# A change to a kernel

A Trainium2 kernel in raw Bass for eight cores. Each change is traced through the code before it is run; then its result is given, and at the end why.

## The inputs

From the reference program:

~~~python
kernel_name = 'mk_seq_postln_d1_jaxref_4096_18357c'
def setup_inputs(seed: int = 0):
    np.random.seed(seed)
    _w = jnp.asarray
    def _L0_attn_setup():
        import jax, jax.numpy as jnp
        import numpy as np
        NUM_HEADS = 32
        NUM_KV_HEADS = 8
        HEAD_DIM = 128
        HIDDEN = 4096
        BLOCK_SIZE = 16
        NUM_BLOCKS = 512
        BLOCKS_PER_REQ = 256
        B, S = (1, 2048)
        ROPE_BASE = 10000.0
        def _rope_cos_sin(seq_len, dim, dtype):
            inv_freq = 1.0 / ROPE_BASE ** (jnp.arange(0, dim, 2, dtype=jnp.float32) / dim)
            t = jnp.arange(seq_len, dtype=jnp.float32)
            freqs = jnp.outer(t, inv_freq)
            emb = jnp.concatenate([freqs, freqs], -1)
            return (jnp.cos(emb).astype(dtype), jnp.sin(emb).astype(dtype))
        def _rotate_half(x):
            d = x.shape[-1] // 2
            return jnp.concatenate([-x[..., d:], x[..., :d]], axis=-1)
        key = jax.random.key(seed)
        ks = jax.random.split(key, 6)
        sc = 0.02
        return {'hidden_states': jax.random.normal(ks[0], (B, S, HIDDEN), jnp.float32), 'k_cache': jax.random.normal(ks[1], (NUM_BLOCKS, NUM_KV_HEADS, BLOCK_SIZE, HEAD_DIM), jnp.float32), 'v_cache': jax.random.normal(ks[2], (NUM_BLOCKS, NUM_KV_HEADS, BLOCK_SIZE, HEAD_DIM), jnp.float32), 'Wq': jax.random.normal(ks[3], (HIDDEN, HIDDEN), jnp.float32) * sc, 'Wo': jax.random.normal(ks[4], (HIDDEN, HIDDEN), jnp.float32) * sc, 'block_table': jax.random.randint(ks[5], (BLOCKS_PER_REQ,), 0, NUM_BLOCKS, jnp.int32)}
    _L0_attn_in = _L0_attn_setup()
    def _L0_ffn_setup():
        import jax, jax.numpy as jnp
        import numpy as np
        UNITS = 4096
        INPUT_SIZE = 4096
        COMPRESSED = INPUT_SIZE * UNITS // 8
        key = jax.random.key(seed)
        k1, k2 = jax.random.split(key)
        x = jax.random.normal(k1, (2, 4096, INPUT_SIZE), dtype=jnp.float32)
        kernel = jax.random.randint(k2, (COMPRESSED,), -1, 2, dtype=jnp.int32).astype(jnp.int8)
        return {'x': x, 'kernel': kernel}
    _L0_ffn_in = _L0_ffn_setup()
    _d = {
        "L0_attn_hidden_states": _L0_attn_in["hidden_states"],
        "L0_attn_k_cache": _L0_attn_in["k_cache"],
        "L0_attn_v_cache": _L0_attn_in["v_cache"],
        "L0_attn_Wq": _L0_attn_in["Wq"],
        "L0_attn_Wo": _L0_attn_in["Wo"],
        "L0_attn_block_table": _L0_attn_in["block_table"],
        "L0_ffn_kernel": _L0_ffn_in["kernel"],
    }
    _x0 = _d["L0_attn_hidden_states"]
    _d["L0_attn_hidden_states"] = jax.random.normal(jax.random.fold_in(jax.random.key(seed), 1), (4, 4096, 4096), dtype=_x0.dtype)
    del _x0
    return _d
~~~

## The kernel

This version passes the check below. Lines that stand in the diff are not repeated here, as marked.

~~~python
import contextlib
import numpy as np
import ml_dtypes
import concourse.bass as bass
import concourse.mybir as mybir
from concourse.bass import IndirectOffsetOnAxis
from concourse.bass_utils import run_bass_kernel_spmd
F32 = mybir.dt.float32
BF16 = mybir.dt.bfloat16
I32 = mybir.dt.int32
I8 = mybir.dt.int8
AF = mybir.ActivationFunctionType
ALU = mybir.AluOpType
NCORES = 8
T = 2048
D = 4096
NH = 32
HD = 128
NKV = 8
NBLK, BS, NSEL = 512, 16, 256
HT = T // 2
NSTEP = 16
NU = 32
UNITS = NSTEP * 4 * NU
NROW = T // 128
NG = 4
NOB = 16
SCALE = float(np.float32(1.0) / np.float32(np.sqrt(np.float32(128.0))))
CSHIFT = 10.0
EPS = 1e-5
SEQ = 4096
_NC_CACHE = None
def _host_tables(core):
    inv_freq = (np.float32(1.0) /
                np.power(np.float32(10000.0),
                         np.arange(0, HD, 2, dtype=np.float32) / np.float32(HD)))
    t = np.arange(SEQ, dtype=np.float32)
    freqs = np.outer(t, inv_freq).astype(np.float32)
    emb = np.concatenate([freqs, freqs], -1)
    cos = np.cos(emb).astype(np.float32)
    sin = np.sin(emb).astype(np.float32)
    off = (core % 2) * T
    cosT = np.ascontiguousarray(cos[off:off + T].T)
    sinT = np.ascontiguousarray(sin[off:off + T].T)
    sinT[64:] = -sinT[64:]
# ... lines 46 to 66 stand in the diff
STAGED = {}
_seen = [0, 0]
for _it, _k in ITEM.items():
    _seen[_k % 2] += 32 if _it[0] == "k" else 16
# ... lines 71 to 104 stand in the diff
    return 24 + 4 * ((row - 12) // 2) + 2 * second + row % 2 + 1
class _Mem:
    pass
SEMS = (
    "d_const", "d_stg0", "d_stg1", "d_tr0", "d_tr1", "d_v0", "d_v1", "d_cs",
    "d_wst0", "d_wst1", "d_wl0", "d_wl1", "d_wos", "d_wb0", "d_wb1", "d_cx0", "d_cx1",
    "d_ct0", "d_ct1", "d_ct2", "d_ct3", "d_z0", "d_z1", "d_xs0", "d_xs1", "d_y0", "d_y1",
# ... lines 112 to 118 stand in the diff
def sync_program(e, m):
    def slot(it):
        return m.stg[ITEM[it] % 2]
    def transpose(it, out):
        e.wait_ge(m.d_stg[ITEM[it] % 2], STAGED[it])
        e.dma_start(out=out, in_=slot(it), transpose=True).then_inc(m.d_tr[ITEM[it] % 2], 16)
    def x_block(i):
        if i == 8:
            e.wait_ge(m.p_a, 64)
        o = (i % 8) * 128
        transpose(("x", i), m.xT.rearrange("p (c t) -> p c t", t=HT)[:, :, o:o + 128])
    def wq_block(n):
        if n >= 2:
            e.wait_ge(m.p_a, 2 * n - 2)
            e.wait_ge(m.d_wst[n % 2], 16 * min(n // 2, 16))
        if n < 32:
            transpose(("wq", n), m.wqT[n % 2].rearrange("p (c o) -> p c o", o=128))
        else:
            e.dma_start(out=m.wqT[n % 2], in_=m.wqTs[n - 32, :, :]).then_inc(m.d_wl[n % 2], 16)
    def wq_store(n):
        e.wait_ge(m.d_tr[ITEM["wq", n] % 2], _moved(("wq", n)))
# ... lines 140 to 146 stand in the diff
            e.wait_ge(m.d_wos, 16 * i)
        transpose(("wo", i), m.wor.rearrange("p (c o) -> p c o", o=128))
    def wo_store(i):
        e.wait_ge(m.d_tr[ITEM["wo", i] % 2], _moved(("wo", i)))
        e.dma_start(out=m.woTs[i, :, :], in_=m.wor).then_inc(m.d_wos, 16)
    def cx_store(hd):
        s, h = divmod(hd, 4)
        head = (s % 8) * 4 + h
        t0 = (s // 8) * HT
        e.wait_ge(m.g_cx, hd + 1)
        e.dma_start(out=m.ctx_s[head, :, t0:t0 + HT], in_=m.ctxn[hd % 2]
                    ).then_inc(m.d_cx[hd % 2], 16)
    def tables(half):
        if half:
            e.wait_ge(m.v_ro, 64)
        t0 = half * HT
        e.dma_start(out=m.cos, in_=m.cos_in[:, t0:t0 + HT]).then_inc(m.d_cs, 16)
        e.dma_start(out=m.sin, in_=m.sin_in[:, t0:t0 + HT]).then_inc(m.d_cs, 16)
    def wo_load(blk):
        if blk < 2:
            e.wait_ge(m.p_a, 128)
        else:
            e.wait_ge(m.p_w, 4 * (blk - 1))
        if blk < NOB:
            e.wait_ge(m.d_wos, 16 * (2 * blk + 2))
        b = blk % NOB
        for h in range(2):
            e.dma_start(out=m.woT[blk % 2][:, h * 4096:(h + 1) * 4096],
                        in_=m.woTs[2 * b + h, :, :]).then_inc(m.d_wb[blk % 2], 16)
    def cx_load(row):
        g, r = divmod(row, 4)
        if g:
            e.wait_ge(m.p_w, ((g - 1) * NOB + NOB - 1) * 4 + r + 1)
        for k in range(2):
            e.wait_ge(m.d_cx[k], 16 * (16 if row < 8 else 32))
        e.dma_start(out=m.ctxT[r].rearrange("p (h t) -> p h t", t=128),
                    in_=m.ctx_s[:, :, row * 128:(row + 1) * 128].rearrange("h d t -> d h t")
                    ).then_inc(m.d_ct[r], 16)
    def x_load(row):
# ... lines 186 to 192 stand in the diff
                    ).then_inc(m.d_z[row % 2], 16)
    def xs_transpose(row):
        e.wait_ge(m.v_fold, row + 1)
        if row >= 2:
            e.wait_ge(m.p_f, 2 * (row - 2) + 2)
        e.dma_start(out=m.xsT[row % 2].rearrange("p (c t) -> p c t", t=128),
                    in_=m.xsb[row % 2], transpose=True).then_inc(m.d_xs[row % 2], 16)
    def y_store(row):
        e.wait_ge(m.v_y, row + 1)
        e.dma_start(out=m.y_out[row * 128:(row + 1) * 128, :], in_=m.z[row % 2]
                    ).then_inc(m.d_y[row % 2], 16)
    e.dma_start(out=m.idx[:, :], in_=m.bt_in.rearrange("(b p) -> p b", p=128),
                allow_slow_non_contiguous=True).then_inc(m.d_const, 16)
    e.dma_start(out=m.ones[:, :], in_=m.ones_c).then_inc(m.d_const, 16)
    e.dma_start(out=m.konst[:, :], in_=m.konst_c).then_inc(m.d_const, 16)
    tables(0)
    for i in range(4):
        x_block(i)
# ... lines 211 to 250 stand in the diff
            for row in range(4):
                cx_load(row)
    wo_store(31)
    cx_store(63)
    for g in range(NG):
        for b in range(NOB):
            if g and b % 3 == 1 and b < 12:
                xs_transpose((g - 1) * 4 + b // 3)
            if g and b % 3 == 1 and 4 <= b <= 13:
                y_store((g - 1) * 4 + b // 3 - 1)
            if b == 14:
                x_load(g * 4)
            if g and b in (2, 5, 8):
                x_load((g - 1) * 4 + b // 3 + 1)
            if g * NOB + b + 2 < NG * NOB:
                wo_load(g * NOB + b + 2)
            if b == NOB - 1 and g + 1 < NG:
                for r in range(4):
                    cx_load((g + 1) * 4 + r)
    for row in (12, 14):
        if row == 14:
            x_load(14)
        x_load(row + 1)
        xs_transpose(row)
        xs_transpose(row + 1)
        y_store(row)
        y_store(row + 1)
    e.wait_ge(m.d_y[0], 16 * 8)
    e.wait_ge(m.d_y[1], 16 * 8)
def gpsimd_program(e, m):
    def stage(it):
        k = ITEM[it]
        kind, i = it
        if k >= 2:
            e.wait_ge(m.d_tr[k % 2], 16 * (k // 2))
        if kind != "k":
            src = {"x": m.x_in, "wq": m.wq_in, "wo": m.wo_in}[kind]
            e.dma_start(out=m.stg[k % 2], in_=src[i * 128:(i + 1) * 128, :]
                        ).then_inc(m.d_stg[k % 2], 16)
            return
        hk = i % NKV
        if i == 0:
            e.wait_ge(m.v_idx, 16)
        for b in range(2):
            e.indirect_dma_start(m.stg[k % 2][:, b * 2048:(b + 1) * 2048], None,
                                 m.kc_in.rearrange("b h r d -> (b h) (r d)"),
                                 IndirectOffsetOnAxis(m.idxh[:, b * 8 + hk:b * 8 + hk + 1], 0)
                                 ).then_inc(m.d_stg[k % 2], 16)
        if i >= 2:
            e.wait_ge(m.p_ctx, 128 * (i - 1))
        for b in range(2):
            e.indirect_dma_start(m.V[i % 2][:, b * 2048:(b + 1) * 2048], None,
                                 m.vc_in.rearrange("b h r d -> (b h) (r d)"),
# ... lines 304 to 344 stand in the diff
        e.dma_start(out=m.fw[:, c * 4096:(c + 1) * 4096],
                    in_=m.fk_in[c * 128:(c + 1) * 128, :]).then_inc(m.d_fk, 16)
def tensor_program(e, m):
    PA = m.PA
    in_bank = {6: None, 7: None}
    sums_in = {6: 0, 7: 0}
# ... lines 351 to 369 stand in the diff
            if sums_in[b]:
                e.wait_ge(m.v_rec, sums_in[b])
            in_bank[b] = a
        mm = e.matmul(bank(b), m.wqT[n % 2][:, c * 128:(c + 1) * 128],
                      m.xT[:, c * HT + tt * 512:c * HT + tt * 512 + 512],
                      start=(c == 0), stop=(c == 31))
# ... lines 376 to 394 stand in the diff
        hd, j = divmod(u, NU)
        if u % 128 == 0:
            e.wait_ge(m.d_v[s % 2], 32 * (s // 2 + 1))
        e.wait_ge(m.a_e, u + 1)
# ... lines 399 to 419 stand in the diff
        blk = g * NOB + b
        if w == 0:
            e.wait_ge(m.a_e, UNITS)
        if r == 0:
            e.wait_ge(m.d_wb[blk % 2], 32 * (blk // 2 + 1))
        if b == 0:
            e.wait_ge(m.d_ct[r], 16 * (g + 1))
        if w >= 4:
            e.wait_ge(m.v_w, w - 3)
        wo = m.woT[blk % 2].rearrange("p (h c o) -> p c h o", h=2, o=128)
        for c in range(NH):
            mm = e.matmul(bank(w % 4, 256), m.ctxT[r][:, c * 128:(c + 1) * 128], wo[:, c, :, :],
                          start=(c == 0), stop=(c == NH - 1))
        mm.then_inc(m.p_w, 1)
    def ffn(row, half):
        if half == 0:
            e.wait_ge(m.d_xs[row % 2], 16 * (row // 2 + 1))
            if row == 0:
                e.wait_ge(m.d_fk, 64)
                e.wait_ge(m.a_cx, 64)
                e.wait_ge(m.v_rec, 128)
        if row or half:
            e.wait_ge(m.v_f, 2 * row + half)
        xs = m.xsT[row % 2]
        for ic in range(4):
            for nn in range(4):
                o = ic * 4096 + half * 2048 + nn * 512
# ... lines 447 to 458 stand in the diff
        if j == 0 and hd:
            context(u - 1)
        elif j == 2:
            context(u - 2)
# ... lines 463 to 473 stand in the diff
            for r in range(4):
                out_tile(g, b, r)
                if g == 0 and b == 0 and r in (1, 2):
                    head_sums(63, r - 1)
                if g and b % 3 == 2 and b <= 11 and r == 1:
                    ffn((g - 1) * 4 + b // 3, 0)
                if g and b % 3 == 0 and 3 <= b <= 12 and r == 0:
                    ffn((g - 1) * 4 + b // 3 - 1, 1)
    for row in (12, 14):
        for k in range(2):
            ffn(row + k, 0)
            ffn(row + k, 1)
def scalar_program(e, m):
    PA = m.PA
    def evacuate(hd):
        e.wait_ge(m.p_ctx, NU * (hd + 1))
        if hd:
            e.wait_ge(m.g_cx, hd)
        e.copy(m.cxf, PA[:, 2048:3072]).then_inc(m.a_cx, 1)
    def deviation(row, second):
        st = m.stat[row % 2]
        e.wait_ge(m.v_p4 if second else m.v_p1, row + 1)
        e.activation(m.attnb[row % 8], m.z[row % 2], AF.Square, st[:, 2:3], 1.0,
                     accum_out=st[:, 3:4]).then_inc(m.a_sq, 1)
        e.wait_ge(m.a_sq, _std(row, second))
        e.activation(st[:, 4:5], st[:, 3:4], AF.Sqrt, m.konst[:, 1:2], 1.0 / D
                     ).then_inc(m.a_std, 1)
    e.wait_ge(m.d_const, 48)
# ... lines 502 to 515 stand in the diff
    evacuate(63)
    for row in range(12):
        deviation(row, 0)
        deviation(row, 1)
    for row in (12, 14):
        deviation(row, 0)
        deviation(row + 1, 0)
        deviation(row, 1)
        deviation(row + 1, 1)
def vector_program(e, m):
# ... lines 526 to 534 stand in the diff
        if a:
            e.wait_ge(m.g_q, a)
# ... lines 537 to 546 stand in the diff
        if hd:
            e.wait_ge(m.g_cx, hd)
        e.reciprocal(m.rcp[:, half * 512:(half + 1) * 512], PA[:, b * 512:b * 512 + 512]
                     ).then_inc(m.v_rec, 1)
    def step():
        nonlocal steps
        steps += 1
        return steps
    def out_tile(g, b, r):
        w = (g * NOB + b) * 4 + r
        row = g * 4 + r
# ... lines 558 to 565 stand in the diff
        st, z = m.stat[row % 2], m.z[row % 2]
        e.wait_ge(m.d_z[row % 2], 16 * (row // 2 + 1))
        e.wait_ge(m.v_w, ((row // 4) * NOB + NOB - 1) * 4 + row % 4 + 1)
        e.scalar_tensor_tensor(z, z, 1.0, m.attnb[row % 8], ALU.mult, ALU.add,
                               accum_out=st[:, 0:1]).then_inc(m.v_l, 1)
        e.wait_ge(m.v_l, step())
        e.tensor_scalar_mul(st[:, 2:3], st[:, 0:1], -1.0 / D).then_inc(m.v_p1, 1)
    def scale_rows(row, second, sem):
        st, z = m.stat[row % 2], m.z[row % 2]
        e.wait_ge(m.a_std, _std(row, second))
        e.reciprocal(st[:, 5:6], st[:, 4:5]).then_inc(m.v_l, 1)
        e.wait_ge(m.v_l, step())
        e.tensor_scalar(z, z, st[:, 2:3], st[:, 5:6], op0=ALU.add, op1=ALU.mult
                        ).then_inc(sem, 1)
    def fold(row):
        z = m.z[row % 2]
        scale_rows(row, 0, m.v_l)
        e.wait_ge(m.v_l, step())
        e.tensor_add(m.f1, z[:, 0:2048], z[:, 2048:4096]).then_inc(m.v_l, 1)
        e.wait_ge(m.v_l, step())
        e.tensor_add(m.f1[:, 0:1024], m.f1[:, 0:1024], m.f1[:, 1024:2048]).then_inc(m.v_l, 1)
        e.wait_ge(m.v_l, step())
        if row >= 2:
            e.wait_ge(m.d_xs[row % 2], 16 * (row // 2))
        e.tensor_add(m.xsb[row % 2], m.f1[:, 0:512], m.f1[:, 512:1024]).then_inc(m.v_fold, 1)
    def add_ffn(row, half):
        st, z = m.stat[row % 2], m.z[row % 2]
        zh = z[:, half * 2048:(half + 1) * 2048]
        e.wait_ge(m.p_f, 2 * row + half + 1)
        e.scalar_tensor_tensor(zh, zh, 1.0, PA[:, 2048:4096], ALU.mult, ALU.add,
                               accum_out=st[:, half:half + 1]).then_inc(m.v_f, 1)
        if half:
            e.wait_ge(m.v_f, 2 * row + 2)
            e.tensor_scalar(st[:, 2:3], st[:, 0:1], st[:, 1:2], -1.0 / D, op0=ALU.add,
                            op1=ALU.mult).then_inc(m.v_p4, 1)
    e.wait_ge(m.d_const, 48)
    for b in range(2):
# ... lines 603 to 641 stand in the diff
                if g == 0 and b == 0 and r in (1, 2):
                    invert(63, r - 1)
                if not g:
                    continue
                row = (g - 1) * 4 + b // 3
                if b % 3 == 1 and r == 0 and 4 <= b <= 13:
                    scale_rows(row - 1, 1, m.v_y)
                if b % 3 == 0 and r == 1 and 3 <= b <= 12:
                    add_ffn(row - 1, 1)
                if b % 3 == 0 and r == 1 and b <= 9:
                    add_rows(row)
                if b % 3 == 1 and r == 0 and b <= 10:
                    fold(row)
                if b % 3 == 2 and r == 2 and b <= 11:
                    add_ffn(row, 0)
    for row in (12, 14):
        add_rows(row)
        add_rows(row + 1)
        fold(row)
        fold(row + 1)
        add_ffn(row, 0)
        add_ffn(row, 1)
        add_ffn(row + 1, 0)
        add_ffn(row + 1, 1)
        scale_rows(row, 1, m.v_y)
        scale_rows(row + 1, 1, m.v_y)
def build_nc():
    nc = bass.Bass("TRN2", target_bir_lowering=False)
    m = _Mem()
    def dram(name, shape, dtype, kind="Internal"):
        return nc.dram_tensor(name, shape, dtype, kind=kind).ap()
    m.x_in = dram("x_in", [T, D], F32, "ExternalInput")
    m.wq_in = dram("wq_in", [D, D], F32, "ExternalInput")
    m.wo_in = dram("wo_in", [D, D], F32, "ExternalInput")
    m.kc_in = dram("kc_in", [NBLK, NKV, BS, HD], F32, "ExternalInput")
    m.vc_in = dram("vc_in", [NBLK, NKV, BS, HD], F32, "ExternalInput")
    m.bt_in = dram("bt_in", [NSEL], I32, "ExternalInput")
    m.fk_in = dram("fk_in", [512, D], I8, "ExternalInput")
    m.cos_in = dram("cos_in", [HD, T], BF16, "ExternalInput")
    m.sin_in = dram("sin_in", [HD, T], BF16, "ExternalInput")
    m.y_out = dram("y_out", [T, D], F32, "ExternalOutput")
    m.wqTs = dram("wqT_s", [32, 128, 4096], BF16)
    m.woTs = dram("woT_s", [32, 128, 4096], BF16)
    m.ctx_s = dram("ctx_s", [NH, HD, T], BF16)
    m.ones_c = nc.inline_tensor(np.ones((128, 128), dtype=np.float32), name="ones_c").ap()
    m.konst_c = nc.inline_tensor(
        np.tile(np.array([[-CSHIFT, EPS, 0.0, 0.0]], dtype=np.float32), (128, 1)),
        name="konst_c").ap()
    base = (nc.sbuf_base + 63) // 64 * 64
# ... lines 691 to 705 stand in the diff
    m.t1 = at("ta", 192512, 512, F32)
    m.t2 = at("tb", 194560, 512, F32)
    m.cos = at("cos", 196608, 1024, BF16)
    m.sin = at("sin", 198656, 1024, BF16)
# ... lines 710 to 717 stand in the diff
    m.xsb = [at(f"xsb{k}", 204800 + 1024 * k, 512, BF16) for k in range(2)]
    m.xsT = [at(f"xsT{k}", 206848 + 1024 * k, 512, BF16) for k in range(2)]
    m.idx = nc.alloc_sbuf_tensor_at("idx", [128, 2], I32, offset=base + 208896)
    m.idxh = nc.alloc_sbuf_tensor_at("idxh", [128, 16], I32, offset=base + 208960)
    m.ones = nc.alloc_sbuf_tensor_at("ones", [128, 128], F32, offset=base + 209024)
    m.konst = nc.alloc_sbuf_tensor_at("konst", [128, 4], F32, offset=base + 209536)
    m.stat = [nc.alloc_sbuf_tensor_at(f"stat{k}", [128, 8], F32, offset=base + 209600 + 32 * k)
              for k in range(2)]
    m.PA = nc.alloc_psum_tensor("PA", [128, 4096], F32)
    with contextlib.ExitStack() as es:
        s = {name: es.enter_context(nc.semaphore(name)) for name in SEMS}
        m.d_const, m.d_cs, m.d_wos, m.d_fk = s["d_const"], s["d_cs"], s["d_wos"], s["d_fk"]
        m.d_stg = [s["d_stg0"], s["d_stg1"]]
        m.d_tr = [s["d_tr0"], s["d_tr1"]]
        m.d_v = [s["d_v0"], s["d_v1"]]
        m.d_wst = [s["d_wst0"], s["d_wst1"]]
        m.d_wl = [s["d_wl0"], s["d_wl1"]]
        m.d_wb = [s["d_wb0"], s["d_wb1"]]
        m.d_cx = [s["d_cx0"], s["d_cx1"]]
        m.d_ct = [s["d_ct0"], s["d_ct1"], s["d_ct2"], s["d_ct3"]]
        m.d_z = [s["d_z0"], s["d_z1"]]
        m.d_xs = [s["d_xs0"], s["d_xs1"]]
        m.d_y = [s["d_y0"], s["d_y1"]]
# ... lines 741 to 747 stand in the diff
        with nc.Block() as block:
            @block.sync
            def _(e):
                sync_program(e, m)
            @block.gpsimd
            def _(e):
                gpsimd_program(e, m)
            @block.tensor
            def _(e):
                tensor_program(e, m)
            @block.vector
            def _(e):
                vector_program(e, m)
            @block.scalar
            def _(e):
                scalar_program(e, m)
    return nc
def _get_nc():
    global _NC_CACHE
    if _NC_CACHE is None:
        _NC_CACHE = build_nc()
    return _NC_CACHE
def kernel(L0_attn_hidden_states, L0_attn_k_cache, L0_attn_v_cache,
           L0_attn_Wq, L0_attn_Wo, L0_attn_block_table, L0_ffn_kernel):
    x = np.ascontiguousarray(np.asarray(L0_attn_hidden_states, dtype=np.float32)
                             .reshape(16384, D))
    wq = np.ascontiguousarray(np.asarray(L0_attn_Wq, dtype=np.float32))
    wo = np.ascontiguousarray(np.asarray(L0_attn_Wo, dtype=np.float32))
    kc = np.ascontiguousarray(np.asarray(L0_attn_k_cache, dtype=np.float32))
    vc = np.ascontiguousarray(np.asarray(L0_attn_v_cache, dtype=np.float32))
    bt = np.ascontiguousarray(np.asarray(L0_attn_block_table, dtype=np.int32))
    fk = np.ascontiguousarray(np.asarray(L0_ffn_kernel, dtype=np.int8).reshape(512, D))
    nc = _get_nc()
    in_maps = []
    for c in range(NCORES):
        cosT, sinT = _host_tables(c)
        in_maps.append({
            "x_in": np.ascontiguousarray(x[c * T:(c + 1) * T]),
            "wq_in": wq, "wo_in": wo, "kc_in": kc, "vc_in": vc,
            "bt_in": bt, "fk_in": fk,
            "cos_in": cosT, "sin_in": sinT,
        })
    res = run_bass_kernel_spmd(nc, in_maps, core_ids=list(range(NCORES)))
    out = np.concatenate([np.asarray(r["y_out"]) for r in res.results], axis=0)
    return out.reshape(4, 4096, 4096)
if __name__ == "__main__":
    build_nc()
    print("build ok")
~~~

## The check

Each version is built for the chip and then run in the instruction-level simulator with its race detector on. The run must end, and the outputs must be finite and agree with the reference within bounds. A version can fail by a data race, a semaphore race, a deadlock, NaN or inf, wrong values, a read of memory that it has not written, or a refusal by the build. The simulator fills memory that was never written with NaN and refuses most reads of bytes that still belong to an earlier tile.

## Change 1, to the kernel above

~~~diff
--- before.py
+++ after.py
@@ -46,21 +46,27 @@
     return cosT.astype(ml_dtypes.bfloat16), sinT.astype(ml_dtypes.bfloat16)
 def _staged_order():
     pro = ([("x", i) for i in range(4)] + [("wq", 0)] + [("x", i) for i in range(4, 8)]
-           + [("wq", 1), ("k", 0), ("wq", 2), ("wq", 3), ("wq", 4)])
-    heads = []
-    for hd in range(64):
-        one = []
-        if hd + 5 < 32:
-            one.append((3, ("wq", hd + 5)))
-        if hd == 28:
-            one += [(1 + 6 * i, ("x", 8 + i)) for i in range(6)]
-        if hd == 29:
-            one += [(5, ("x", 14)), (11, ("x", 15))]
-        if hd >= 32:
-            one.append((3, ("wo", hd - 32)))
+           + [("wq", 1), ("k", 0), ("wq", 2)])
+    heads = [[] for _ in range(64)]
+    heads[0] = [(3, ("wq", 3)), (12, ("wq", 4))]
+    heads[1] = [(1, ("k", 1)), (24, ("wq", 5))]
+    heads[2] = [(0, ("wq", 6)), (12, ("wq", 7))]
+    heads[3] = [(0, ("wq", 8)), (22, ("wq", 9))]
+    for hd in range(4, 27):
+        if hd % 4 == 1:
+            heads[hd].append((12, ("k", hd // 4 + 1)))
+            continue
+        if hd % 4 == 2:
+            heads[hd].append((12, ("wq", hd + 5)))
+        if hd + 6 < 32:
+            heads[hd].append((24 if hd % 4 == 2 else 12, ("wq", hd + 6)))
+    heads[28] = [(16, ("x", 8)), (24, ("x", 9))]
+    heads[29] = [(10, ("x", 10)), (18, ("x", 11)), (26, ("x", 12))]
+    heads[30] = [(2, ("x", 13)), (10, ("x", 14)), (18, ("x", 15)), (28, ("k", 8))]
+    for hd in range(32, 64):
+        heads[hd].append((3, ("wo", hd - 32)))
         if hd % 4 == 1 and hd // 4 + 1 < NSTEP:
-            one.append((17, ("k", hd // 4 + 1)))
-        heads.append(one)
+            heads[hd].append((17, ("k", hd // 4 + 1)))
     return pro, heads
 PRO, HEADS = _staged_order()
 ITEM = {it: k for k, it in enumerate(PRO + [it for one in HEADS for _, it in one])}
@@ -71,34 +77,32 @@
     STAGED[_it] = _seen[_k % 2]
 def _moved(it):
     return 16 * (ITEM[it] // 2 + 1)
-def _proj(s, slot):
-    if s == NSTEP - 1:
-        return 256
-    if s == 7:
-        return max(0, (slot - 47) * 256 // 80)
-    if slot < 0:
-        return 0
-    hd, j = divmod(slot, 32)
-    return 64 * hd + (2, 6, 6)[j] if j < 3 else 64 * hd + 2 * (j + 1)
+def _proj(u):
+    if u >= 0 and u % NU == 1:
+        u += 1
+    if u < 992:
+        return min(2048, 96 + 2 * (u + 1) + min(96, max(0, u - 31)))
+    if u < 1024:
+        return 2048 + 3 * (u - 991)
+    return min(4096, 2144 + 2 * (u - 1023))
 ROTATE = {}
-for _s in range(NSTEP - 1):
-    for _slot in range(128):
-        for _t in range(_proj(_s, _slot - 1) // 32, _proj(_s, _slot) // 32):
-            ROTATE.setdefault(_s * 128 + _slot + 1, []).append((_s + 1) * 8 + _t)
-VSUM = [j for j in range(2, NU) if j % 4 != 3]
-NV = len(VSUM) + 1
-NP = 7
-def _v_took(u):
-    j = u % NU
-    return NV * (u // NU) + VSUM.index({0: 2, 1: 5}.get(j, j)) + 1
-def _g_took(u):
-    j = u % NU
-    return NP * (u // NU) + max(j - 7, 0) // 4 + 1
+for _u in range(UNITS):
+    for _t in range(_proj(_u - 1) // 32, _proj(_u) // 32):
+        ROTATE.setdefault(_u + 1, []).append(_t)
+GG = 3
+NV = 7
+NP = 10
+TAKEN = (1, 1, 6, 7, 8, 9, 10)
+def _free(u):
+    hd, j = divmod(u, NU)
+    g = j // 4
+    if g == GG:
+        return "g_acc", NP * hd + 2 + j - 4 * GG
+    return "v_acc", NV * hd + g + (g < GG)
 def _sum_bank(hd, half):
     if hd == 63:
         return 7 - half
-    u = (hd + 1) * NU + (5, 9)[half]
-    return 7 - (_proj(u // 128, u % 128 - 1) // 32) % 2
+    return 7 - (_proj((hd + 1) * NU + (9, 11)[half] - 1) // 32) % 2
 def _std(row, second):
     if row < 12:
         return 2 * row + second + 1
@@ -112,7 +116,7 @@
     "d_fk",
     "p_a", "p_s", "p_ctx", "p_sum", "p_w", "p_f",
     "a_e", "a_cx", "a_sq", "a_std",
-    "v_idx", "v_ro", "v_acc", "v_m", "v_rec", "v_w", "v_l", "v_p1", "v_fold", "v_f", "v_p4",
+    "v_idx", "v_ro", "v_acc", "v_rec", "v_w", "v_l", "v_p1", "v_fold", "v_f", "v_p4",
     "v_y",
     "g_q", "g_acc", "g_cx",
 )
@@ -140,7 +144,7 @@
         e.dma_start(out=m.wqTs[n, :, :], in_=m.wqT[n % 2]).then_inc(m.d_wst[n % 2], 16)
     def k_block(s):
         if s >= 2:
-            e.wait_ge(m.p_s, 128 * (s - 1) + 1)
+            e.wait_ge(m.p_s, 128 * (s - 1))
         transpose(("k", s), m.K[s % 2].rearrange("p (c q) -> p c q", q=128))
     def wo_block(i):
         if i:
@@ -186,7 +190,8 @@
         if row < 2:
             e.wait_ge(m.p_sum, 128)
             e.wait_ge(m.g_cx, 64)
-            e.wait_ge(m.d_cx[1], 16 * 32)
+            for k in range(2):
+                e.wait_ge(m.d_cx[k], 16 * 32)
         else:
             e.wait_ge(m.d_y[row % 2], 16 * (row // 2))
         e.dma_start(out=m.z[row % 2], in_=m.x_in[row * 128:(row + 1) * 128, :]
@@ -211,40 +216,51 @@
     wq_block(0)
     for i in range(4, 8):
         x_block(i)
-    wq_store(0)
     wq_block(1)
     k_block(0)
+    wq_store(0)
+    wq_block(2)
     wq_store(1)
-    wq_block(2)
     wq_store(2)
-    wq_block(3)
-    wq_store(3)
-    wq_block(4)
     for hd in range(64):
-        if hd + 4 < 32:
-            wq_store(hd + 4)
+        if hd < 28 and hd != 2:
+            n = hd + 3 if hd == 0 else hd + 3 if hd == 1 else hd + 4
+            wq_block(n)
+            wq_store(n)
+        if hd == 2:
+            wq_block(5)
+            wq_store(5)
+        if hd in (28, 29):
+            wq_block(hd + 4)
+        if hd == 32:
+            wq_block(34)
         if hd == 29:
-            x_block(14)
-            cx_store(28)
-            x_block(15)
-            k_block(8)
-        if hd + 5 < 64:
-            wq_block(hd + 5)
-        if hd == 28:
-            tables(1)
             for i in range(8, 11):
                 x_block(i)
-        if hd and hd != 29:
+            tables(1)
+        if hd == 30:
+            x_block(12)
+            x_block(13)
+        if hd:
             cx_store(hd - 1)
-        if hd == 28:
-            for i in range(11, 14):
-                x_block(i)
+        if hd == 2:
+            wq_block(6)
+            wq_store(6)
+        if hd == 29:
+            x_block(11)
+        if hd == 30:
+            x_block(14)
+            x_block(15)
+        if 32 <= hd < 61:
+            wq_block(hd + 3)
+        if hd == 30:
+            k_block(8)
+        elif hd % 4 == 1 and hd // 4 + 1 < NSTEP and hd != 29:
+            k_block(hd // 4 + 1)
         if hd >= 32:
             if hd > 32:
                 wo_store(hd - 33)
             wo_block(hd - 32)
-        if hd % 4 == 1 and hd // 4 + 1 < NSTEP and hd != 29:
-            k_block(hd // 4 + 1)
         if hd == 62:
             wo_load(0)
             wo_load(1)
@@ -304,41 +320,59 @@
                                  IndirectOffsetOnAxis(m.idxh[:, b * 8 + hk:b * 8 + hk + 1], 0)
                                  ).then_inc(m.d_v[i % 2], 16)
     def rotated(a):
-        s, i = divmod(a, 8)
-        o = (i // 2) * HT + (i % 2) * 512
+        n, tt = divmod(a, 2)
+        o = (n % 4) * HT + tt * 512
+        if n >= 4 and tt == 0:
+            e.wait_ge(m.p_s, NU * (n - 3))
         e.wait_ge(m.v_ro, a + 1)
-        e.tensor_add(m.qT[s % 2][:, o:o + 512], m.t1, m.t2).then_inc(m.g_q, 1)
+        e.tensor_add(m.qT[:, o:o + 512], m.t1, m.t2).then_inc(m.g_q, 1)
     def normalized(hd):
         e.wait_ge(m.a_cx, hd + 1)
         e.wait_ge(m.v_rec, 2 * (hd + 1))
         if hd >= 2:
             e.wait_ge(m.d_cx[hd % 2], 16 * (hd // 2))
         e.tensor_mul(m.ctxn[hd % 2], m.cxf, m.rcp).then_inc(m.g_cx, 1)
+    def first_parts(hd):
+        if hd:
+            e.wait_ge(m.p_sum, 2 * hd)
+        e.wait_ge(m.v_acc, NV * hd + 2)
+        e.tensor_add(m.acc, m.part[NV * hd % 3], m.part[(NV * hd + 1) % 3]).then_inc(m.g_acc, 1)
+    def part(hd, k):
+        e.wait_ge(m.v_acc, NV * hd + k + 1)
+        e.wait_ge(m.g_acc, NP * hd + TAKEN[k] - 1)
+        e.tensor_add(m.acc, m.acc, m.part[(NV * hd + k) % 3]).then_inc(m.g_acc, 1)
+    def chunk(u):
+        hd, j = divmod(u, NU)
+        e.wait_ge(m.a_e, u + 1)
+        e.wait_ge(m.g_acc, NP * hd + 1 + j - 4 * GG)
+        e.tensor_add(m.acc, m.acc, m.E[u % 12]).then_inc(m.g_acc, 1)
     for it in PRO[:10]:
         stage(it)
     for a in range(2):
         rotated(a)
     for it in PRO[10:]:
         stage(it)
-    for a in range(2, 8):
-        rotated(a)
+    rotated(2)
     for u in range(UNITS):
         hd, j = divmod(u, NU)
         for slot, it in HEADS[hd]:
             if slot == j:
                 stage(it)
+        if hd and j == 1:
+            part(hd - 1, 6)
         for a in ROTATE.get(u, ()):
             rotated(a)
-        if j == 13 and hd:
+        if j == 11:
+            first_parts(hd)
+        if j // 4 == GG:
+            chunk(u)
+        if j == 17:
+            part(hd, 2)
+        if hd and j == 21:
             normalized(hd - 1)
-        if j % 4 == 3 and j >= 7:
-            e.wait_ge(m.a_e, u + 1)
-            if j == 7:
-                e.wait_ge(m.v_m, hd)
-                e.tensor_add(m.accg, m.E[(u - 4) % 8], m.E[u % 8]).then_inc(m.g_acc, 1)
-            else:
-                e.wait_ge(m.g_acc, _g_took(u) - 1)
-                e.tensor_add(m.accg, m.accg, m.E[u % 8]).then_inc(m.g_acc, 1)
+        if j in (24, 27, 30):
+            part(hd, j // 3 - 5)
+    part(63, 6)
     normalized(63)
     e.wait_ge(m.p_ctx, UNITS)
     for c in range(4):
@@ -351,19 +385,19 @@
     sums = 0
     def bank(b, n=512):
         return PA[:, b * 512:b * 512 + n]
-    def project(s, k):
-        i, c = divmod(k, 32)
-        h, tt = divmod(i, 2)
-        a, n = s * 8 + i, s * 4 + h
-        b = 6 + i % 2
+    def project(k):
+        a, c = divmod(k, 32)
+        n, tt = divmod(a, 2)
+        b = 6 + a % 2
         if c == 0:
             if tt == 0:
                 if n < 32:
                     e.wait_ge(m.d_tr[ITEM["wq", n] % 2], _moved(("wq", n)))
                 else:
                     e.wait_ge(m.d_wl[n % 2], 16 * ((n - 32) // 2 + 1))
-            if s % 8 == 0 and h == 0:
-                for x in range(s + tt * 4, s + tt * 4 + 4):
+            if n % 32 == 0:
+                x0 = n // 4 + tt * 4
+                for x in range(x0, x0 + 4):
                     e.wait_ge(m.d_tr[ITEM["x", x] % 2], _moved(("x", x)))
             if a >= 2:
                 e.wait_ge(m.v_ro, a - 1)
@@ -376,19 +410,19 @@
         if c == 31:
             mm.then_inc(m.p_a, 1)
     def scores(u):
-        s, slot = divmod(u, 128)
-        h, j = divmod(slot, NU)
-        if slot == 0:
+        s = u // 128
+        hd, j = divmod(u, NU)
+        if u % 128 == 0:
             e.wait_ge(m.d_tr[ITEM["k", s] % 2], _moved(("k", s)))
         if j == 0:
-            e.wait_ge(m.g_q, s * 8 + 2 * h + 2)
+            e.wait_ge(m.g_q, 2 * hd + 2)
         if u >= 2:
             e.wait_ge(m.a_e, u - 1)
         kc = m.K[s % 2][:, j * 128:(j + 1) * 128]
         b = (u % 2) * 2
-        q = m.qT[s % 2]
-        e.matmul(bank(b), kc, q[:, h * HT:h * HT + 512], start=True, stop=True)
-        e.matmul(bank(b + 1), kc, q[:, h * HT + 512:(h + 1) * HT], start=True, stop=True
+        q = m.qT[:, (hd % 4) * HT:(hd % 4 + 1) * HT]
+        e.matmul(bank(b), kc, q[:, 0:512], start=True, stop=True)
+        e.matmul(bank(b + 1), kc, q[:, 512:HT], start=True, stop=True
                  ).then_inc(m.p_s, 1)
     def context(u):
         s = u // 128
@@ -399,21 +433,21 @@
         if j == 0 and hd:
             e.wait_ge(m.a_cx, hd)
         vc = m.V[s % 2][:, j * 128:(j + 1) * 128]
-        E = m.E[u % 8]
+        E = m.E[u % 12]
         e.matmul(bank(4), vc, E[:, 0:512], start=(j == 0), stop=(j == 31))
         e.matmul(bank(5), vc, E[:, 512:1024], start=(j == 0), stop=(j == 31)
                  ).then_inc(m.p_ctx, 1)
     def head_sums(hd, half):
         nonlocal sums
         b = _sum_bank(hd, half)
-        e.wait_ge(m.v_m, hd + 1)
+        e.wait_ge(m.g_acc, NP * (hd + 1))
         if in_bank[b] is not None:
             e.wait_ge(m.v_ro, in_bank[b] + 1)
         if sums_in[b]:
             e.wait_ge(m.v_rec, sums_in[b])
         sums += 1
         sums_in[b] = sums
-        e.matmul(bank(b), m.ones[:, :], m.acc0[hd % 2][:, half * 512:(half + 1) * 512],
+        e.matmul(bank(b), m.ones[:, :], m.acc[:, half * 512:(half + 1) * 512],
                  start=True, stop=True).then_inc(m.p_sum, 1)
     def out_tile(g, b, r):
         w = (g * NOB + b) * 4 + r
@@ -447,12 +481,11 @@
                 mm = e.matmul(bank(4 + nn), xs[:, ic * 128:(ic + 1) * 128], m.fw[:, o:o + 512],
                               start=(ic == 0), stop=(ic == 3))
         mm.then_inc(m.p_f, 1)
-    for k in range(256):
-        project(0, k)
+    for k in range(_proj(-1)):
+        project(k)
     e.wait_ge(m.d_const, 48)
     scores(0)
     for u in range(UNITS):
-        s, slot = divmod(u, 128)
         hd, j = divmod(u, NU)
         if u + 1 < UNITS:
             scores(u + 1)
@@ -463,11 +496,10 @@
             context(u - 1)
         elif j >= 3:
             context(u - 1)
-        if hd and j in (5, 9):
-            head_sums(hd - 1, j // 9)
-        if s + 1 < NSTEP:
-            for k in range(_proj(s, slot - 1), _proj(s, slot)):
-                project(s + 1, k)
+        if hd and j in (9, 11):
+            head_sums(hd - 1, j // 11)
+        for k in range(_proj(u - 1), _proj(u)):
+            project(k)
     context(UNITS - 1)
     for g in range(NG):
         for b in range(NOB):
@@ -502,14 +534,15 @@
     for u in range(UNITS):
         hd, j = divmod(u, NU)
         e.wait_ge(m.p_s, u + 1)
-        if u >= 8:
-            e.wait_ge(m.p_ctx, u - 7)
-            if j % 4 == 3:
-                e.wait_ge(m.g_acc, _g_took(u - 8))
+        if u >= 12:
+            e.wait_ge(m.p_ctx, u - 11)
+            taker, count = _free(u - 12)
+            if taker == "g_acc":
+                e.wait_ge(m.g_acc, count)
             else:
-                e.wait_ge(m.v_acc, _v_took(u - 8))
+                e.wait_ge(m.v_acc, count)
         b = (u % 2) * 1024
-        e.activation(m.E[u % 8], PA[:, b:b + 1024], AF.Exp, m.konst[:, 0:1], SCALE
+        e.activation(m.E[u % 12], PA[:, b:b + 1024], AF.Exp, m.konst[:, 0:1], SCALE
                      ).then_inc(m.a_e, 1)
         if j == 1 and hd:
             evacuate(hd - 1)
@@ -526,9 +559,8 @@
     PA = m.PA
     steps = 0
     def rotate(a):
-        i = a % 8
-        b = 6 + i % 2
-        t0 = (i % 2) * 512
+        b = 6 + a % 2
+        t0 = (a % 2) * 512
         ps = PA[:, b * 512:b * 512 + 512]
         e.wait_ge(m.d_cs, 32 * (a // 64 + 1))
         e.wait_ge(m.p_a, a + 1)
@@ -537,10 +569,15 @@
         e.tensor_mul(m.t1[0:64, :], ps[64:128, :], m.sin[64:128, t0:t0 + 512])
         e.tensor_mul(m.t1[64:128, :], ps[0:64, :], m.sin[0:64, t0:t0 + 512])
         e.tensor_mul(m.t2, ps, m.cos[:, t0:t0 + 512]).then_inc(m.v_ro, 1)
-    def whole(hd):
-        e.wait_ge(m.v_acc, NV * (hd + 1))
-        e.wait_ge(m.g_acc, NP * (hd + 1))
-        e.tensor_add(m.acc0[hd % 2], m.acc0[hd % 2], m.accg).then_inc(m.v_m, 1)
+    def reduce(hd, g):
+        q = NV * hd + g - (g > GG)
+        G = hd * 8 + g
+        if q >= 3:
+            h3, k3 = divmod(q - 3, NV)
+            e.wait_ge(m.g_acc, NP * h3 + TAKEN[k3])
+        e.wait_ge(m.a_e, 4 * G + 4)
+        e.tensor_reduce(m.part[q % 3], m.E4[G % 3].rearrange("p (k t) -> p t k", k=4),
+                        mybir.AxisListType.X, ALU.add).then_inc(m.v_acc, 1)
     def invert(hd, half):
         b = _sum_bank(hd, half)
         e.wait_ge(m.p_sum, 2 * hd + half + 1)
@@ -558,8 +595,6 @@
         e.wait_ge(m.p_w, w + 1)
         if b == 0 and row >= 8:
             e.wait_ge(m.a_std, _std(row - 8, 1))
-        if w == 4 * NOB:
-            e.wait_ge(m.g_acc, NP * 64)
         e.tensor_copy(m.attnb[row % 8][:, b * 256:(b + 1) * 256],
                       PA[:, (w % 4) * 512:(w % 4) * 512 + 256]).then_inc(m.v_w, 1)
     def add_rows(row):
@@ -603,39 +638,22 @@
         for hk in range(NKV):
             e.tensor_scalar(m.idxh[:, b * 8 + hk:b * 8 + hk + 1], m.idx[:, b:b + 1], 8, hk,
                             op0=ALU.mult, op1=ALU.add).then_inc(m.v_idx, 1)
-    for a in range(8):
+    for a in range(3):
         rotate(a)
     for u in range(UNITS):
         hd, j = divmod(u, NU)
-        if j in VSUM:
-            v = _v_took(u)
-            E = m.E[u % 8]
-            acc = m.acc0[hd % 2] if j % 2 == 0 else m.acc1
-            e.wait_ge(m.a_e, u + 1)
-            if j == 2:
-                if hd >= 2:
-                    e.wait_ge(m.p_sum, 2 * (hd - 1))
-                e.tensor_add(acc, m.E[(u - 2) % 8], E).then_inc(m.v_acc, 1)
-            elif j == 5:
-                e.tensor_add(acc, m.E[(u - 4) % 8], E).then_inc(m.v_acc, 1)
-            else:
-                back = _v_took(u - 2 if j % 2 == 0 else u - 4)
-                e.wait_ge(m.v_acc, back)
-                e.tensor_add(acc, acc, E).then_inc(m.v_acc, 1)
-            if j == 30:
-                e.wait_ge(m.v_acc, v)
-                e.tensor_add(acc, acc, m.acc1).then_inc(m.v_acc, 1)
-        if hd and j == 2:
-            whole(hd - 1)
+        if j % 4 == 3 and j // 4 != GG:
+            reduce(hd, j // 4)
         for a in ROTATE.get(u, ()):
             rotate(a)
-        if hd and j in (6, 10):
-            invert(hd - 1, j // 10)
-    whole(63)
+        if hd and j in (9, 11):
+            invert(hd - 1, j // 11)
     for g in range(NG):
         for b in range(NOB):
             for r in range(4):
                 if g == 0 and b == 0 and r == 0:
+                    e.wait_ge(m.v_acc, NV * 64)
+                if g == 1 and b == 0 and r == 0:
                     for k in range(2):
                         e.wait_ge(m.d_tr[k], 16 * ((len(ITEM) + 1 - k) // 2))
                 out_tile(g, b, r)
@@ -691,15 +709,15 @@
     def at(name, off, cols, dtype):
         return nc.alloc_sbuf_tensor_at(name, [128, cols], dtype, offset=base + off)[:, :]
     m.xT = at("xT", 0, 32768, BF16)
-    m.qT = [at(f"qT{k}", 65536 + 8192 * k, 4096, BF16) for k in range(2)]
-    m.K = [at(f"K{k}", 81920 + 8192 * k, 4096, BF16) for k in range(2)]
-    m.V = [at(f"V{k}", 98304 + 8192 * k, 4096, BF16) for k in range(2)]
-    m.wqT = [at(f"wqT{k}", 114688 + 8192 * k, 4096, BF16) for k in range(2)]
-    m.stg = [at(f"stg{k}", 131072 + 8192 * k, 4096, BF16) for k in range(2)]
-    m.E = [at(f"E{k}", 147456 + 2048 * k, 1024, BF16) for k in range(8)]
-    m.acc0 = [at(f"accv{k}", 163840 + 4096 * k, 1024, F32) for k in range(2)]
-    m.acc1 = at("accw", 172032, 1024, F32)
-    m.accg = at("accg", 176128, 1024, F32)
+    m.qT = at("qT", 65536, 4096, BF16)
+    m.E4 = [at(f"E{k}", 73728 + 8192 * k, 4096, BF16) for k in range(3)]
+    m.E = [m.E4[k // 4][:, k % 4 * 1024:(k % 4 + 1) * 1024] for k in range(12)]
+    m.K = [at(f"K{k}", 98304 + 8192 * k, 4096, BF16) for k in range(2)]
+    m.V = [at(f"V{k}", 114688 + 8192 * k, 4096, BF16) for k in range(2)]
+    m.wqT = [at(f"wqT{k}", 131072 + 8192 * k, 4096, BF16) for k in range(2)]
+    m.stg = [at(f"stg{k}", 147456 + 8192 * k, 4096, BF16) for k in range(2)]
+    m.part = [at(f"part{k}", 163840 + 4096 * k, 1024, F32) for k in range(3)]
+    m.acc = at("acc", 176128, 1024, F32)
     m.rcp = at("rcp", 180224, 1024, F32)
     m.cxf = at("cxf", 184320, 1024, F32)
     m.ctxn = [at(f"ctxn{k}", 188416 + 2048 * k, 1024, BF16) for k in range(2)]
@@ -710,8 +728,8 @@
     m.wor = at("wor", 200704, 4096, BF16)
     m.woT = [at(f"woT{k}", 16384 * k, 8192, BF16) for k in range(2)]
     m.ctxT = [at(f"ctxT{k}", 32768 + 8192 * k, 4096, BF16) for k in range(4)]
-    m.fw = at("fw", 81920, 16384, BF16)
-    m.attnb = [at(f"attnb{k}", (65536 if k < 2 else 98304) + 8192 * k, 4096, BF16)
+    m.fw = at("fw", 98304, 16384, BF16)
+    m.attnb = [at(f"attnb{k}", (65536 if k < 4 else 98304) + 8192 * k, 4096, BF16)
                for k in range(8)]
     m.z = [at(f"z{k}", 163840 + 16384 * k, 4096, F32) for k in range(2)]
     m.f1 = at("fold", 196608, 2048, F32)
@@ -741,7 +759,7 @@
         m.p_a, m.p_s, m.p_ctx = s["p_a"], s["p_s"], s["p_ctx"]
         m.p_sum, m.p_w, m.p_f = s["p_sum"], s["p_w"], s["p_f"]
         m.a_e, m.a_cx, m.a_sq, m.a_std = s["a_e"], s["a_cx"], s["a_sq"], s["a_std"]
-        m.v_idx, m.v_ro, m.v_acc, m.v_m = s["v_idx"], s["v_ro"], s["v_acc"], s["v_m"]
+        m.v_idx, m.v_ro, m.v_acc = s["v_idx"], s["v_ro"], s["v_acc"]
         m.v_rec, m.v_w, m.v_l, m.v_p1 = s["v_rec"], s["v_w"], s["v_l"], s["v_p1"]
         m.v_fold, m.v_f, m.v_p4, m.v_y = s["v_fold"], s["v_f"], s["v_p4"], s["v_y"]
         m.g_q, m.g_acc, m.g_cx = s["g_q"], s["g_acc"], s["g_cx"]
~~~

### Trace

1. The diff in order.
 - `_staged_order`: new item order over `stg[0/1]`, `d_stg`, `d_tr`.
 - `_proj`, `ROTATE`, `_free`, `TAKEN`, `_sum_bank`: projection schedule, counts for `v_acc` and `g_acc`, banks 6 and 7.
 - `SEMS`: `v_m` goes. `k_block` waits for one less `p_s`. `x_load` waits on both `d_cx`.
 - Sync loop reordered. Gpsimd: single `qT`, new `first_parts`, `part`, `chunk`.
 - Tensor: `project(k)`, `E[u % 12]`, sums from `acc` at j 9 and 11. Scalar: 12 slots of E.
 - Vector: `tensor_reduce` over groups of four E tiles, `part[3]`. The d_tr wait moves to g=1, and a v_acc wait is added at g=0.
 - SBUF map: `qT`, `E4`, `K`, `V`, `wqT`, `stg`, `part`, `acc`, `fw`, `attnb`.

2. SBUF map. `qT` is 65536..73728, `E4` ..98304, `K` ..114688, `V` ..131072, `wqT` ..147456, `stg` ..163840, `part` ..176128, `acc` ..180224, where `rcp` begins. These are contiguous with no overlap and no growth. `E[k]` is a 2048-byte slice of `E4[k//4]`; slot u%12 lies in group (u//4)%3, which matches `G % 3`.

3. `_proj`. `_proj(-1)`=96: three tiles, matching `range(3)` on Vector and rotated 0, 1, 2 on Pool. `_proj(30)`=158, at least the 128 that scores(32) needs. From u=31 it is 67+3u to u=127, then 194+2u, reaching 2048 at u=927. It resumes at 992 with 2051. By u=1022 it is 2141, above the 2112 for head 32 (`g_q` >= 66); the a=65 rotation falls at u=1014. 4096 comes at u=1999. The `u += 1` at j=1 leaves it monotone.

4. Single `qT`: is head n-4 still being read when head n is rotated in? `rotated` waits `p_s >= NU*(n-3)`, exactly the end of head n-4's scores. Can that wait block? The tile 64n+32 completes at u=32n-81, so Pool meets it at 32(n-3)+16, when p_s has already reached that count. n=4: loop 75 against p_s 32. Closed.

5. Counts of the sum. Reduces k=0..6 are groups 0,1,2,4,5,6,7. Pool per head: first_parts gives g_acc 1, four chunks 2..5, parts k=2..6 give 6..10. `TAKEN` = (1,1,6,7,8,9,10) agrees, and part waits 5,6,7,8,9. `_free`: g=2 gives 7hd+3 and g=4 gives 7hd+4, the right v_acc; j=12 gives 10hd+2, its chunk. Exp(u) also waits `p_ctx` u-11, which is context(u-12) done. No slot of E is rewritten early.

6. Cycle among these waits? reduce k=3 at j=19 needs first_parts (j=11); k=5 at 27 needs part 2 (17); k=6 at 31 needs part 3 (24); next head's k=0 at 3 needs part 4 (27), k=1 at 7 needs part 5 (30), k=2 at 11 needs part 6 (j=1). Exp of j=24 needs chunk j=12. first_parts(hd) waits p_sum 2hd, issued by TensorE at j=9 and 11, which wait g_acc 10hd from Pool at j=1. Each wait looks back, or to a peer that can reach the same trip. The p_sum wait also protects `acc` from overwriting while the ones-matmul reads it.

7. Banks 6/7. `_sum_bank` uses `_proj(u-1)` at j 9 or 11, the state before TensorE projects in that trip, so both engines name one bank. The running tile a uses 6+a%2 and the sum the other. The sum waits `v_ro` of the earlier tile, whose rotation comes at trip u at the latest, ahead of `invert`. In the plateau 2048 (heads 29, 30) both halves take bank 7; the second waits v_rec of the first, given at Vector's j=9. Project tiles wait v_rec as well. No collision of banks appears.

8. Staging order. Items: wq3=12, wq4=13, k1=14, wq5..wq9=15..19, wq10=20, k2=21, wq11=22. Sync at hd=5 issues wq9 then k2, and wq10 only at hd=6. Does that swap break the d_tr counts? The counts are per parity: k2 is slot 1 after wq9, wq10 is slot 0 after wq8. Both can be staged at once, and each parity keeps its order. Likewise k3=26 before wq14=25, k7=46 before wq30=45, k9=59 before wo1=58. All swaps are between opposite parities, so `_moved` and `STAGED` hold.

9. Do stage and sync waits close a loop? wq4 staged at u=12 needs wq2 moved, which needs p_a 2. k1 at 33 needs wq3 moved, p_a 4 at u=15. wq5 at 56 needs wq4, p_a 6 at 42. wq7 at 76 needs wq5, p_a 8 at 63. wq6 moves after g_cx 2 (Pool trip 85) and p_a 10 (85); wq8 is staged at 96. wq9 at 118 needs wq7, p_a 12 at 106. k2 at 172 needs wq9, p_a 16 at 159. wq11 at 204 needs wq10, p_a 18 at 191. Steady: sync's cx_store needs Pool's j=21 of its own head, before the next use.

10. Half change. x8, x9 are staged at 912, 920; x_block(8) waits p_a 64 (927). x10..x12 at 938, 946, 954 need x8..x10. tables(1) waits v_ro 64 (trip 928). cx_store(28) is met at 949, then x11; x13 at 962 needs x11. cx_store(29) at 981 precedes x14, and k8, staged at 988, needs x14. Project 2048 at 992 waits x8..x15, all reachable. wq34 waits p_a 66 (1013), needed from 1039; wq_block(hd+3) waits p_a 2hd+4 (32hd+15), needed at 32hd+47; n=63 at hd=60. The d_wst waits of 256 cover every store of that parity before the reloads.

11. `k_block` now waits `p_s >= 128*(s-1)`: units 0..128(s-1)-1 are all steps up to s-2, so K's old slot is finished. The former extra unit was not needed.

12. Tail reuse. `attnb[0..3]` lie over qT and E4, written in g=0. p_w >= 1 follows all contexts in TensorE order, which the Trainium skill's tensor engine page gives for matmuls. Vector's own reduces: new wait v_acc 448. Pool's chunk reads of head 63 are of slots 0..3 (u=2028..2031); exp 2040..2043 waited for them in g_acc, and TensorE waited a_e 2048. Ordered without the removed g_acc wait. `attnb[4..7]` over wqT and stg begin in g=1, where the d_tr wait moved. fold's `f1` reaches into `wor`, only after that wait and wo_load's d_wos.

13. `fw` covers K and V, 98304..131072, after p_ctx 2048. z0 covers part and acc: p_sum 128 follows g_acc 640. z1 covers rcp, cxf, ctxn, t1 and t2: g_cx 64 and both d_cx. Closed.

14. New operand: `tensor_reduce` on VectorE, bf16 SBUF input seen as [128,1024,4], reduced over the free axis X into fp32 [128,1024]. The skill's vector page allows free-axis reduction, in 1x mode. fp32 output avoids low-precision accumulation. The positional order of axis and op is not settled by the printed code; a small risk. Pool adds mix bf16 E with fp32 acc in SBUF, no PSUM operand.

15. Weighing. No fault follows from the traced lines. The riskiest new access is attnb[1] over the E slots that Pool reads, closed by exp's `e.wait_ge(m.g_acc, count)` and `e.wait_ge(m.a_e, UNITS)`. Residual risk lies in the long chains of sync and Pool waits and in the reduce call. The forecast is that the version passes.

Verdict before the run: it passes the check (chance of passing: 84 in 100).

### Result

The version passed the check. It also gave the right result on a Trainium2 chip.

## Why change 1 passed

A near version read memory that it had not written, or went out of bounds:

~~~text
RuntimeError: Attempt to read data for sbuf tensor Eg0_57 (id: 20) accessed memory that's potentially conflicting with
  - E0_45 (line 708, 
~~~

From that version to this one:

~~~diff
--- before.py
+++ after.py
@@ -219,6 +219,6 @@
     wq_block(1)
     k_block(0)
+    wq_store(0)
     wq_block(2)
-    wq_store(0)
     wq_store(1)
     wq_store(2)
@@ -645,11 +645,13 @@
         if j % 4 == 3 and j // 4 != GG:
             reduce(hd, j // 4)
-        if hd and j in (7, 11):
-            invert(hd - 1, j // 11)
         for a in ROTATE.get(u, ()):
             rotate(a)
+        if hd and j in (9, 11):
+            invert(hd - 1, j // 11)
     for g in range(NG):
         for b in range(NOB):
             for r in range(4):
+                if g == 0 and b == 0 and r == 0:
+                    e.wait_ge(m.v_acc, NV * 64)
                 if g == 1 and b == 0 and r == 0:
                     for k in range(2):
@@ -709,6 +711,6 @@
     m.xT = at("xT", 0, 32768, BF16)
     m.qT = at("qT", 65536, 4096, BF16)
-    m.E = [at(f"E{k}", 73728 + 2048 * k, 1024, BF16) for k in range(12)]
-    m.E4 = [at(f"Eg{k}", 73728 + 8192 * k, 4096, BF16) for k in range(3)]
+    m.E4 = [at(f"E{k}", 73728 + 8192 * k, 4096, BF16) for k in range(3)]
+    m.E = [m.E4[k // 4][:, k % 4 * 1024:(k % 4 + 1) * 1024] for k in range(12)]
     m.K = [at(f"K{k}", 98304 + 8192 * k, 4096, BF16) for k in range(2)]
     m.V = [at(f"V{k}", 114688 + 8192 * k, 4096, BF16) for k in range(2)]
~~~

The likeliest place to break was the four-tile sum. ScalarE writes `m.E[u % 12]`, but VectorE reads a whole group through `m.E4[G % 3]`. The passing map makes every `m.E[k]` a slice: `m.E4[k // 4][:, k % 4 * 1024:(k % 4 + 1) * 1024]`. Writer and reader therefore use one tensor, and slot u%12 lies in group (u//4)%3.

The near version allocated `E{k}` and `Eg{k}` separately over the same bytes. Its message names exactly that pair: a read of `Eg0_57` met bytes belonging to `E0_45`. The rule comes from the check and the message: for most reads, bytes must be read under the allocation that wrote them. The numerical addresses were the same, so this says nothing of harm on a chip.

Reuse of the twelve slots holds through `e.wait_ge(m.p_ctx, u - 11)` and the `_free` count.

The same edit put `rotate` before `invert`. By the code, at u = 75 the second sum of head 1 takes bank 6 and waits for `v_ro` 9, which `rotate(8)` gives in that same trip. The old order would have put `invert(1, 1)` first, waiting for that sum: a likely deadlock behind the reported error, not run. The same pattern comes earlier, at u = 43, with `invert(0, 1)` and `rotate(5)`. The edit also put `wq_store(0)` before `wq_block(2)`, whose wait for `d_wst[0]` only that store can meet: by the code, another deadlock.

The trace in hindsight. The forecast was right. Steps 5 to 7 carried it; step 2 gave the slice that matters but never asked under which name the bytes were written.

Step 4: "completes at u=32n-81" holds for n = 7 to 31; from n = 33 it is 32n-33. The wait still closes.

Step 10: "Project 2048 at 992 waits x8..x15" is false: it waits for x8..x11, and `project(2080)`, at u = 1002, waits for x12..x15. "needed from 1039" should be 1040, and "needed at 32hd+47" should be 32hd+48.

Step 14 left the argument order of `tensor_reduce` as a guess; the pass settles it.

To carry over. When a change reads several buffers as one wider operand, check that the narrow writes are slices of that same allocation, not a second allocation at the same offset. When it moves a wait on another engine within a trip, check that what the awaited instruction itself needs is issued earlier.
